# A change to a kernel

A Trainium2 kernel in raw Bass. Each change is traced through the code before it is run; then its result is given, and at the end why.

## The inputs

From the reference program:

~~~python
kernel_name = 'mk_audio_tower_d1_tok_audfeat2048_r4_778e33'
~~~

The reference program's inputs, by name, type and shape:

~~~text
x: float32 [64, 125, 64]
L0_tok_W: float32 [1024, 512]
L0_tok_b: float32 [512]
L0_tok_g1: float32 [1024]
L0_tok_b1: float32 [1024]
L0_tok_g2: float32 [512]
L0_tok_b2: float32 [512]
L0_attn_w_gate: float32 [2816, 512]
L0_attn_g_gate: float32 [512]
L0_attn_w_down: float32 [512, 1408]
L0_attn_g_down: float32 [1408]
L0_ffn_router_w: float32 [32, 512]
L0_ffn_w_gate: float32 [32, 512, 192]
L0_ffn_w_up: float32 [32, 512, 192]
L0_ffn_w_down: float32 [32, 192, 512]
~~~

## The kernel

This version passes the check below. Parts that the changes do not touch are left out, as marked.

~~~python
import concourse.bass as bass
from concourse import mybir
from contextlib import ExitStack
F32 = mybir.dt.float32
F32R = mybir.dt.float32r
BF16 = mybir.dt.bfloat16
F16 = mybir.dt.float16
I32 = mybir.dt.int32
ALU = mybir.AluOpType
ACT = mybir.ActivationFunctionType
AX = mybir.AxisListType
NB, NPATCH, TIN, FEAT = 64, 7, 16, 64
TOK = NB * NPATCH
NG, G = 4, TOK // 4
KIN = TIN * FEAT
KC = KIN // 128
D = 512
DC = D // 128
I1 = 1408
IC = I1 // 128
NE, TOPK, IE = 32, 8, 192
P = 128
# ... lines 23 to 37 stand in the diff
    eng.wait_ge(sem, value)
class Step:
    def __init__(self, k, u, first=False, last=False):
        self.k, self.u, self.first, self.last = k, u, first, last
    def upto(self, d):
        return U * self.k + (self.u + d + 1)
    def tile(self, d):
        return U * self.k + (self.u + d)
    def slot(self, d, n):
# ... lines 47 to 52 stand in the diff
        return isinstance(self.k, int) and self.u + d < 0
    def beyond(self, d):
        return self.last and self.u + d >= U
def steps_from(eng, more_i, more_ready):
# ... lines 57 to 70 stand in the diff
        def sb(name, shape, dt):
            return ctx.enter_context(nc.sbuf_tensor(name, shape, dt))
        def sem(name):
            return ctx.enter_context(nc.semaphore(name))
        big = sb("big", [128, 22 * D], F32)
        w_in_raw = big[:, :].rearrange("p (b d) -> p b d", b=22)
        vec_row = big[0:1, 0:4 * D]
        at = [0]
        def late(cols, dt=F32):
# ... lines 80 to 89 stand in the diff
        spare = [0]
        def after(cols):
            spare[0] += cols
            assert spare[0] <= DC * I1
# ... lines 94 to 117 stand in the diff
        h = sb("h", [G, NG, D], F32)
        h_work = sb("h_work", [G, 2, D], F32)
        q1_t = sb("q1_t", [128, DC, TOK], BF16)
        bias_bc = sb("bias_bc", [G, D], F32)
# ... lines 122 to 124 left out
        gdn_bc = sb("gdn_bc", [G, I1], F32)
# ... lines 126 to 133 left out
        abs_sum = sb("abs_sum", [128, 8 + DC], F32)
        abs_tot = sb("abs_tot", [128, 2], F32)
        zeros = sb("zeros", [128, ROW], F32)
# ... lines 137 to 139 left out
        ident = sb("ident", [128, 128], F32)
        ident16 = sb("ident16", [128, 128], BF16)
        ident_h = sb("ident_h", [128, 128], F16)
# ... lines 143 to 146 left out
        before = sb("before", [G, NG, TOK], BF16)
        rw_t = sb("rw_t", [128, DC, NE], F32)
# ... lines 149 to 166 left out
        iota_e16 = sb("iota_e16", [NE, 1], F16)
        iota_t = sb("iota_t", [NE, NT], F32)
        before_e = sb("before_e", [NE, NE], F32)
        ones16 = sb("ones16", [NE, 128], F16)
        neg16 = sb("neg16", [1, NE], F16)
        rank_pm = sb("rank_pm", [NE, TOK], F32)
        t_a = sb("t_a", [NE, NT], F32)
        t_b = sb("t_b", [NE, NT], F32)
        t_c = sb("t_c", [NE, NT], F32)
        owner = sb("owner", [NE, NT], F16)
        shift = sb("shift", [NE, NT], F16)
# ... lines 178 to 185 stand in the diff
        hit = sb("hit", [128, TOK], F16)
        idx_f = sb("idx_f", [128, 4], F32)
        idx = sb("idx", [128, 4], I32)
# ... lines 189 to 191 left out
        def bank(b, n=1):
            return ps[:, b:b + n, :].rearrange("p b c -> p (b c)")
        def q2t_parts(g):
            b = 6 if g < 3 else 0
            return ((0, 9), bank(b)), ((9, IC), bank(b + 1))
        def q1t_part(g):
            return ps[:, (4, 4, 7, 6)[g], 0:DC * G // 2]
        def z_bank(g):
            return bank(7 if g < 3 else 2)[0:G, :]
        def low_half(t):
            return t.bitcast(F16)[:, 0::2]
# ... lines 203 to 218 stand in the diff
        ld_patch = sem("ld_patch")
# ... lines 220 to 227 stand in the diff
        ld_part1 = [sem(f"ld_part1_{g}") for g in range(NG)]
        dve_chain = sem("dve_chain")
        pool_chain = sem("pool_chain")
        root_ready = sem("root_ready")
        root_done = sem("root_done")
        consts = sem("consts")
# ... lines 234 to 250 left out
        wt_ready = sem("wt_ready")
        wd_ready = sem("wd_ready")
# ... lines 253 to 263 left out
        q2t_done = sem("q2t_done")
# ... lines 265 to 275 left out
        rows_out = sem("rows_out")
        sums_ready = sem("sums_ready")
# ... lines 278 to 292 left out
        idx_ready = sem("idx_ready")
        add_ready = sem("add_ready")
        gu_done = sem("gu_done")
        xt_done = sem("xt_done")
# ... lines 297 to 313 stand in the diff
        DOWN_PART = [0, 3, 6, 9, 11]
        win_v = w_in.rearrange("p (b d) -> p b d", b=22)
        wdown_v = w_down.rearrange("p (c d) -> p c d", c=IC)
# ... lines 317 to 319 left out
        def store(eng, g, done):
            eng.wait_ge(fin_ready, g + 1)
            eng.dma_start(out_v[g * G:(g + 1) * G, :], part[0][:, g, :]).then_inc(done, 16)
        @block.sync
        def _(sp):
            def load_x(g):
                sp.dma_start(xt[:, g, :], x[g * G:(g + 1) * G, :]).then_inc(ld_x[g], 16)
            def load_down_piece(m):
                a, b = DOWN_PART[m], DOWN_PART[m + 1]
                sp.dma_start(w_down_raw[:, a:b, :], wdown_v[:, a:b, :]).then_inc(ld_wdown[m], 16)
            load_x(0)
            for n in range(2):
                sp.dma_start(raw_flat[:, n * 4 * D:(n + 1) * 4 * D],
                             w_tok.rearrange("(p c) n -> p (c n)", c=KC)[:, n * 4 * D:(n + 1) * 4 * D]
# ... lines 334 to 344 left out
            load_in_piece(3)
            for m in range(4):
                load_down_piece(m)
# ... lines 348 to 416 stand in the diff
        @block.gpsimd
        def _(pool):
            chain = [0]
            def link(ins):
                chain[0] += 1
                ins.then_inc(pool_chain, 1)
                pool.wait_ge(pool_chain, chain[0])
            link(nc.gpsimd.memset(ones[:, :], 1.0))
            link(nc.gpsimd.memset(ident[:, :], 0.0))
            link(nc.gpsimd.affine_select(out=ident[:, :], in_=ident[:, :], compare_op=ALU.not_equal, fill=1.0,
                                         base=0, pattern=[[-1, 128]], channel_multiplier=1))
            link(nc.gpsimd.tensor_copy(ident16[:, :], ident[:, :]))
            nc.gpsimd.tensor_copy(ident_h[:, :], ident[:, :])
# ... lines 430 to 434 left out
            nc.gpsimd.memset(zeros[:, :], 0.0).then_inc(consts, 1)
# ... lines 436 to 443 left out
            def affine(g):
# ... lines 445 to 447 left out
                link(nc.gpsimd.tensor_tensor(h[:, g, :], h[:, g, :], g2_bc[:, :], ALU.mult))
                nc.gpsimd.tensor_tensor(h[:, g, :], h[:, g, :], b2_bc[:, :], ALU.add).then_inc(affine_ready, 1)
            def down_gain(g):
# ... lines 451 to 453 left out
                if g >= 2:
                    pool.wait_ge(q2t_done, g - 1)
                nc.gpsimd.tensor_tensor(swg[:, g % 2, :], swi[:, g % 2, :], gdn_bc[:, :], ALU.mult).then_inc(swg_ready, 1)
            root()
            link(nc.gpsimd.memset(before[:, :, :], 1.0))
            nc.gpsimd.affine_select(out=before[:, :, :], in_=before[:, :, :], compare_op=ALU.is_gt, fill=-1.0,
                                    base=0, pattern=[[-G, NG], [1, TOK]], channel_multiplier=-1).then_inc(consts, 1)
            link(nc.gpsimd.memset(before_e[:, :], 1.0))
            nc.gpsimd.affine_select(out=before_e[:, :], in_=before_e[:, :], compare_op=ALU.is_gt, fill=0.0,
                                    base=0, pattern=[[1, NE]], channel_multiplier=-1).then_inc(consts, 1)
# ... lines 464 to 470 stand in the diff
            def levels_down(m):
                if m == 0:
                    pool.wait_ge(tot_read, 2)
                w = w_down_raw[:, DOWN_PART[m]:DOWN_PART[m + 1], :]
                nc.gpsimd.tensor_scalar(w, w, wscale[:, 1:2], MAGIC, ALU.mult, ALU.add).then_inc(pool_level_ready, 1)
# ... lines 476 to 496 left out
            def gather(st, d):
                if st.beyond(d):
                    return
                s = st.slot(d, 4)
                pool.wait_ge(idx_ready, st.upto(d))
# ... lines 502 to 509 stand in the diff
                s, n = st.slot(d, 4), st.slot(d, 2)
                pool.wait_ge(y_ready, st.upto(d))
                pool.wait_ge(add_ready, st.upto(d))
                wait(pool, added[n], st.added(d - 2))
# ... lines 514 to 520 stand in the diff
            for st in steps_from(pool, more_i, more_ready):
                gather(st, 3)
                scatter(st, -1)
            scatter(Step(st.k, U - 1), 0)
        @block.scalar
        def _(act):
            act.dma_start(vec_row, vecs.rearrange("(a n) -> a n", a=1)).then_inc(ld_vec, 16)
            act.dma_start(gb_c[:, :], gb1).then_inc(ld_patch, 16)
            def spread(n):
                act.wait_ge(bc_done, n + 1)
                dst = (bias_bc, g2_bc, b2_bc, gin_bc)[n]
                nc.scalar.activation(dst[:, :], bank(2 + n)[0:G, :], ACT.Copy).then_inc(bc_ready, 1)
            def patch_half(g):
# ... lines 534 to 538 left out
                for c in range(KC // 2):
                    last = nc.scalar.activation(patch_t[g % 2][:, c, :], patch_bank(g, c), ACT.Identity,
                                                scale=gb_c[:, c:c + 1], bias=gb_c[:, KC + c:KC + c + 1])
# ... lines 542 to 555 left out
            def abs_down(m):
# ... lines 557 to 559 left out
                nc.scalar.activation(junk[:, 0:(b - a) * D], w_down_raw[:, a:b, :].rearrange("p c d -> p (c d)"), ACT.Abs,
                                     accum_out=abs_sum[:, 8 + m:9 + m]).then_inc(abs_down_ready, 1)
            def copy_q1t(g):
                act.wait_ge(q1t_done, g + 1)
                nc.scalar.activation(q1_t[:, :, g * G:(g + 1) * G],
                                     q1t_part(g).bitcast(F16).rearrange("p (c t) -> p c t", c=DC),
                                     ACT.Identity, scale=1024.0, bias=unshift[:, 0:1]).then_inc(q1t_ready, 1)
            def sign_in(n):
                act.wait_ge(level_ready, n + 1)
                nc.scalar.activation(w_t4[:, :, 2 * n * 128:(2 * n + 2) * 128].rearrange("p c (b q) -> p b c q", b=2),
                                     w_in_raw[:, 2 * n:2 * n + 2, :].rearrange("p b (c q) -> p b c q", c=DC), ACT.Sign,
                                     bias=neg_magic[:, 0:1]).then_inc(wt_ready, 1)
            def sign_down(m):
                act.wait_ge(pool_level_ready, m + 1)
                a, b = DOWN_PART[m], DOWN_PART[m + 1]
                nc.scalar.activation(wd_t[:, a:b, :], w_down_raw[:, a:b, :], ACT.Sign, bias=neg_magic[:, 0:1]
                                     ).then_inc(wd_ready, 1)
            def silu1(g):
# ... lines 578 to 581 left out
                nc.scalar.activation(swi[:, g % 2, :], bank(0, 3)[0:G, 0:I1], ACT.Silu, scale=deq[:, g:g + 1]
                                     ).then_inc(sig_ready, 1)
            act.wait_ge(consts, 1)
            prepare(0, ACT.Silu)
# ... lines 586 to 614 left out
            def square2(g):
                act.wait_ge(swi_ready, g + 1)
                scrap(ssq2_ready, g + 1)
                nc.scalar.activation(junk[0:G, 0:I1], swi[:, g % 2, :], ACT.Square, accum_out=ssq[:, 4 + g:5 + g]
                                     ).then_inc(ssq2_ready, 1)
            def scale2(g):
                act.wait_ge(fscale_ready, g + 1)
                nc.scalar.activation(swg[:, g % 2, :], swg[:, g % 2, :], ACT.Identity, scale=fscale[:, g:g + 1],
                                     bias=magic[0:G, 0:1]).then_inc(scaled_ready, 1)
            def copy_q2t(g):
                act.wait_ge(q2t_done, g + 1)
                if g:
                    act.wait_ge(q2t_ready, g)
                for (a, b), src in q2t_parts(g):
                    last = nc.scalar.activation(q2_t[:, a:b, g * G:(g + 1) * G],
                                                src[:, 0:(b - a) * G // 2].bitcast(F16).rearrange("p (c t) -> p c t", t=G),
                                                ACT.Identity, scale=1024.0, bias=unshift[:, 0:1])
                last.then_inc(q2t_ready, 1)
            def copy_xrt(g):
# ... lines 634 to 636 left out
                nc.scalar.activation(xr_t[:, g % 2, :, :], bank(3 + g % 2)[:, 0:DC * G].rearrange("p (c t) -> p c t", c=DC),
                                     ACT.Copy).then_inc(xrt_ready, 1)
# ... lines 639 to 663 left out
            nc.scalar.activation(mask_pm[:, :], bank(7)[0:NE, 0:TOK // 2].bitcast(BF16), ACT.Identity, scale=2.0,
                                 bias=minus_one[0:NE, 0:1]).then_inc(flip_ready, 1)
            prepare(2, ACT.Silu)
            def x_turned(st, d):
                if st.beyond(d):
                    return
                act.wait_ge(xt_done, st.upto(d))
                wait(act, gu_done, st.upto(d - 2))
                nc.scalar.activation(x_t[:, st.slot(d, 2), :, :],
                                     bank(2 + st.slot(d, 2)).rearrange("p (c t) -> p c t", c=4), ACT.Copy
                                     ).then_inc(xt_ready, 1)
            def y_out(st, d):
                if st.early(d):
                    return
# ... lines 678 to 689 stand in the diff
            for g in (1, 3):
                store(act, g, act_out_done)
            act.wait_ge(act_out_done, 16 * 2)
        @block.tensor
        def _(pe):
            def transpose_patch(g):
# ... lines 696 to 699 left out
                for c in range(KC):
                    last = nc.tensor.transpose(patch_bank(g, c), xt[:, g, c::KC], ident[0:G, 0:G])
# ... lines 702 to 722 left out
            def transpose_q1(g):
# ... lines 724 to 731 left out
                for c in range(DC):
                    last = nc.tensor.transpose(q1t_part(g)[:, c * G // 2:(c + 1) * G // 2].bitcast(F16),
                                               low_half(h_work[:, g % 2, c * 128:(c + 1) * 128]), ident_h[0:G, 0:G])
                last.then_inc(q1t_done, 1)
            def total(which):
                if which == 0:
                    pe.wait_ge(abs_in_ready, 8)
                else:
                    pe.wait_ge(abs_down_ready, DC)
# ... lines 741 to 757 left out
            def products(g, half_):
                for a in range(0, I1, 512):
                    w = min(512, I1 - a)
                    if g == 0:
                        pe.wait_ge(wt_ready, -(-(half_ * I1 + a + w) // 256))
                    for c in range(DC):
# ... lines 764 to 767 left out
            def transpose_q2(g):
# ... lines 769 to 773 left out
                for (a, b), dst in q2t_parts(g):
                    if a and g in (1, 2):
                        pe.wait_ge(z_read, g)
                    for c in range(a, b):
                        last = nc.tensor.transpose(dst[:, (c - a) * G // 2:(c - a + 1) * G // 2].bitcast(F16),
                                                   low_half(swg[:, g % 2, c * 128:(c + 1) * 128]), ident_h[0:G, 0:G])
                last.then_inc(q2t_done, 1)
            def mlp_out(g, between=None):
                pe.wait_ge(q2t_ready, g + 1)
                if g == 0:
                    pe.wait_ge(wd_ready, DC)
                for c in range(IC):
                    if between is not None and c == IC // 2:
                        transpose_q2(between)
                    last = nc.tensor.matmul(z_bank(g), q2_t[:, c, g * G:(g + 1) * G], wd_t[:, c, :],
                                            start=c == 0, stop=c == IC - 1)
                last.then_inc(z_done, 1)
            def transpose_row(g):
# ... lines 792 to 794 left out
                for c in range(DC):
                    last = nc.tensor.transpose(bank(3 + g % 2)[:, c * G:(c + 1) * G], rows[:, g, c * 128:(c + 1) * 128],
                                               ident[0:G, 0:G])
                last.then_inc(xrt_done, 1)
            def logits_product(g):
# ... lines 800 to 804 left out
                for c in range(DC):
                    last = nc.tensor.matmul(bank(5 + g % 2)[0:G, 0:NE], xr_t[:, g % 2, c, :], rw_t[:, c, :], start=c == 0, stop=c == DC - 1)
                last.then_inc(logit_done, 1)
            pe.wait_ge(consts, 1)
# ... lines 809 to 846 left out
            logits_product(0)
            logits_product(1)
            transpose_row(2)
# ... lines 850 to 856 stand in the diff
                nc.tensor.transpose(bank(7)[0:NE, g * G // 2:(g + 1) * G // 2].bitcast(BF16), mask[:, g, :],
                                    ident16[0:G, 0:G])
                last = nc.tensor.matmul(bank(0)[0:NE, 0:TOK], mask[:, g, :], before[:, g, :], start=False, stop=g == NG - 1)
            last.then_inc(rank_done, 1)
            def place_row(st, d, b=7):
# ... lines 862 to 864 left out
                wait(pe, idx_ready, st.upto(d - 1))
                if isinstance(t, int):
                    pick = ident16[0:NE, t:t + 1]
                else:
                    pick = owner[:, bass.ds(t, 1)]
# ... lines 870 to 909 stand in the diff
                             ).then_inc(place_done, 1)
            for t in (1, 2):
                nc.tensor.matmul(bank(3 + t)[:, 0:TOK], ident16[0:NE, t:t + 1].broadcast_to([NE, 128]), place[:, :],
# ... lines 913 to 922 left out
            pe.wait_ge(idx_ready, 3)
            pe.wait_ge(table_ready, 1)
            for st in steps_from(pe, more_i, more_ready):
                place_row(st, 3)
# ... lines 927 to 933 stand in the diff
            chain = [0]
            def link(ins):
                chain[0] += 1
                ins.then_inc(dve_chain, 1)
                dve.wait_ge(dve_chain, chain[0])
            def moments(src, n, slot=0):
# ... lines 940 to 942 left out
                link(nc.vector.bn_aggr(mv[:, slot, :], stats[:, 0:n // 512, :].rearrange("p c s -> p (c s)")))
            powers = [0]
            def power(src, scale, eps):
                return get_power(ask_power(src, scale, eps))
            def ask_power(src, scale, eps):
                n = powers[0]
                powers[0] += 1
                nc.vector.tensor_scalar(root_in[:, n:n + 1], src, scale, eps, ALU.mult, ALU.add).then_inc(root_ready, 1)
# ... lines 951 to 954 left out
            def norm_patch(g):
# ... lines 956 to 958 left out
                nc.vector.tensor_scalar(xt[:, g, :], xt[:, g, :], mv[:, 0, 0:1], rstd[:, 0:1], ALU.subtract, ALU.mult
                                        ).then_inc(xhat_ready, 1)
            def patch_half(g):
# ... lines 962 to 966 left out
                for c in range(KC // 2, KC):
                    last = nc.vector.tensor_scalar(patch_t[g % 2][:, c, :], patch_bank(g, c), gb_c[:, c:c + 1],
                                                   gb_c[:, KC + c:KC + c + 1], ALU.mult, ALU.add)
                last.then_inc(patch_dve, 1)
            def quant_scale(which, g, norm):
                n = 4 * which + g
                link(nc.vector.tensor_scalar(amax[:, n:n + 1], amax[:, n:n + 1], norm[:, 0:1], EPS5, ALU.mult, ALU.max))
                link(nc.vector.reciprocal(qscale[:, :], amax[:, n:n + 1]))
                return nc.vector.tensor_scalar(fscale[:, g:g + 1], qscale[:, :], 127.0, norm[:, 0:1], ALU.mult, ALU.mult)
            def token_sum(g):
# ... lines 977 to 979 left out
                nc.vector.tensor_tensor(h[:, g, :], bank(2 + g % 2)[0:G, :], bias_bc[:, :], ALU.add).then_inc(tok_read, 1)
            def token_norm(g):
# ... lines 982 to 984 left out
                nc.vector.tensor_scalar(h[:, g, :], h[:, g, :], mv[:, 0, 0:1], rstd[:, 0:1], ALU.subtract, ALU.mult
                                        ).then_inc(norm_ready, 1)
            def quantise1(g):
# ... lines 988 to 995 left out
                link(nc.vector.scalar_tensor_tensor(work, h[:, g, :], mv[:, 0, 0:1], gin_bc[:, :], ALU.subtract, ALU.mult))
                link(nc.vector.tensor_reduce(amax[:, g:g + 1], work, AX.X, ALU.max, apply_absolute_value=True))
                link(quant_scale(0, g, get_power(n)))
                nc.vector.tensor_scalar(work, work, fscale[:, g:g + 1], QUANT_MAGIC, ALU.mult, ALU.add).then_inc(q1_ready, 1)
            def weight_scale(which, size, nth):
                dve.wait_ge(tot_done, nth)
                w = slice(which, which + 1)
                link(nc.vector.tensor_reduce(abs_tot[:, w], bank(5)[:, ABS_COLS[which]], AX.X, ALU.add))
                link(nc.vector.tensor_scalar(wmean[:, w], abs_tot[:, w], 1.0 / size, EPS5, ALU.mult, ALU.max))
# ... lines 1005 to 1009 left out
            def levels(n):
                w = w_in_raw[:, 2 * n:2 * n + 2, :]
                nc.vector.tensor_scalar(w, w, wscale[:, 0:1], MAGIC, ALU.mult, ALU.add).then_inc(level_ready, 1)
# ... lines 1013 to 1018 left out
            dve.wait_ge(consts, 1)
# ... lines 1020 to 1055 left out
            def factor2(g):
                n = 4 + g
                dve.wait_ge(swg_ready, g + 1)
                link(nc.vector.tensor_reduce(amax[:, n:n + 1], swg[:, g % 2, :], AX.X, ALU.max, apply_absolute_value=True))
                quant_scale(1, g, get_power(norm2[g])).then_inc(fscale_ready, 1)
            def residual(g):
                dve.wait_ge(z_done, g + 1)
                link(nc.vector.tensor_scalar(deq2[:, :], amax[:, 4 + g:5 + g], 1.0 / 127.0, wmean[0:G, 1:2],
                                             ALU.mult, ALU.mult))
                nc.vector.scalar_tensor_tensor(h[:, g, :], z_bank(g), deq2[:, 0:1], h[:, g, :], ALU.mult, ALU.add
# ... lines 1066 to 1070 left out
            def row(g, n):
                nc.vector.tensor_scalar(rows[:, g, 0:D], h[:, g, :], mv[:, g, 0:1], get_power(n), ALU.subtract, ALU.mult
                                        ).then_inc(row_ready, 1)
            def top(g):
# ... lines 1075 to 1079 left out
                nc.vector.tensor_scalar(neg_max[:, g:g + 1], top8[:, 0:1], -1.0, None, ALU.mult).then_inc(max_ready, 1)
# ... lines 1081 to 1105 left out
            def picked_weights():
# ... lines 1107 to 1109 left out
                for g in range(NG):
                    last = nc.vector.scalar_tensor_tensor(picked[:, g, :], expo[:, g, :], esum[:, g:g + 1], mask[:, g, :],
                                                          ALU.mult, ALU.mult, accum_out=psum8[:, g:g + 1])
                link(last)
                link(nc.vector.reciprocal(psum8[:, :], psum8[:, :]))
                for g in range(NG):
                    last = nc.vector.tensor_scalar(rows[:, g, D:ROW], picked[:, g, :], psum8[:, g:g + 1], None, ALU.mult)
# ... lines 1117 to 1119 left out
            rank = bank(0)[0:NE, 0:TOK]
            nc.vector.tensor_scalar(count[:, :], rank[:, 0:1], -1.0, -2.0 * P, ALU.mult, ALU.add).then_inc(count_ready, 1)
            dve.wait_ge(flip_ready, 1)
            link(nc.vector.scalar_tensor_tensor(rank_pm[:, :], rank, float(P), mask_pm[:, :], ALU.add, ALU.mult))
            dve.wait_ge(count_ready, 1)
            nc.vector.scalar_tensor_tensor(place[:, :], rank_pm[:, :], count[:, 0:1], trow[0:NE, :], ALU.add, ALU.add
                                           ).then_inc(place_ready, 1)
            def find(st, d, b=7):
                if st.beyond(d):
                    return
# ... lines 1130 to 1139 stand in the diff
                    dve.wait_ge(added[st.slot(0, 2)], st.added(-4))
                nc.vector.tensor_copy(add_idx[:, s:s + 1], idx[:, s:s + 1]).then_inc(add_ready, 1)
            zero = Step(0, 0)
            find(zero, 0)
            link(nc.vector.tensor_scalar(n_over[:, :], count[:, :], 0.0, None, ALU.is_gt))
            link(nc.vector.scalar_tensor_tensor(n_over[:, :], count[:, :], float(P), n_over[:, :], ALU.is_gt, ALU.add))
            nc.vector.scalar_tensor_tensor(n_over[:, :], count[:, :], 2.0 * P, n_over[:, :], ALU.is_gt, ALU.add
                                           ).then_inc(over_ready, 1)
            find(zero, 1, 4)
# ... lines 1149 to 1155 stand in the diff
            link(nc.vector.tensor_scalar(t_b[:, :], t_a[:, :], 0.0, None, ALU.is_ge))
            link(nc.vector.scalar_tensor_tensor(t_b[:, :], t_a[:, :], n_over[:, 0:1], t_b[:, :], ALU.is_lt, ALU.mult))
            link(nc.vector.tensor_scalar(t_c[:, :], iota_t[:, :], iota_e[:, 0:1], None, ALU.is_equal))
            link(nc.vector.tensor_tensor(t_c[:, :], t_c[:, :], t_b[:, :], ALU.add))
            link(nc.vector.tensor_copy(owner[:, :], t_c[:, :]))
            link(nc.vector.scalar_tensor_tensor(t_b[:, :], t_a[:, :], 1.0, t_b[:, :], ALU.add, ALU.mult))
            link(nc.vector.tensor_scalar(t_b[:, :], t_b[:, :], 2.0 * P, None, ALU.mult))
            nc.vector.scalar_tensor_tensor(shift[:, :], t_c[:, :], -FAR, t_b[:, :], ALU.mult, ALU.add
                                           ).then_inc(owner_ready, 1)
            dve.wait_ge(tables_done, 1)
            link(nc.vector.tensor_scalar(slots2[:, :], bank(1)[:, 0:NT], iota_far[:, 0:1], None, ALU.add))
            nc.vector.tensor_copy(owner_row[:, :], bank(1)[0:1, NT:2 * NT]).then_inc(table_ready, 1)
            dve.wait_ge(table_ready, 1)
            for st in steps_from(dve, more_i, more_ready):
                t, s = st.tile(0), st.slot(0, 4)
                if isinstance(t, int):
                    gate = got[:, s, D + t:D + t + 1]
# ... lines 1173 to 1188 stand in the diff
                dve.wait_ge(ld_part1[g], 16)
# ... lines 1190 to 1195 stand in the diff
        "in_vecs": np.concatenate([b_tok, g2, b2, g_in]),
        "in_gb1": np.concatenate([g1.reshape(128, KC), b1.reshape(128, KC)], axis=1),
        "in_mlp_w_in": w_in.reshape(22, 128, DC, 128).transpose(3, 0, 2, 1).reshape(128, 22 * D),
# ... lines 1199 to 1207 stand in the diff
         "L0_ffn_w_down"]
def kernel(**inputs):
    import concourse.bacc as bacc
    import numpy as np
# ... lines 1212 to 1214 left out
    for name, a in laid_out(*[np.asarray(inputs[n]) for n in _ARGS]).items():
        arrays[name] = np.ascontiguousarray(a)
        args.append(nc.dram_tensor(name, a.shape, mybir.dt.from_np(a.dtype), kind="ExternalInput").ap())
    out = nc.dram_tensor("out_0", (NB, NPATCH, D), F32, kind="ExternalOutput").ap()
    program(nc, *args, out)
    r = run_bass_kernel_spmd(nc, [arrays], core_ids=[0])
    return r.results[0]["out_0"]
~~~

## The check

Each version is built for the chip and then run in the instruction-level simulator with its race detector on. The run must end, and the outputs must be finite and agree with the reference within bounds. A version can fail by a data race, a semaphore race, a deadlock, NaN or inf, wrong values, a read of memory that it has not written, or a refusal by the build. The simulator fills memory that was never written with NaN and refuses most reads of bytes that still belong to an earlier tile.

## Change 1, to the kernel above

~~~diff
--- before.py
+++ after.py
@@ -23,15 +23,18 @@
 NT = 64
 ROW = D + NE
 ROWS = P + TOK
-IH = IE // 2
-WG = 2 * 4 * IE
-WCOLS = WG + 2 * D
+IB = IE - P
+WG = 2 * DC * IE
+WCOLS = WG + D
+PAIR = 2 * WCOLS + D
 MAGIC = 1.5 * 2.0 ** 23
 QUANT_MAGIC = MAGIC + 0x3E00
 FAR = 1024.0
-U = 4
+NO_TOKEN = 1024
+U = 8
 EPS6, EPS5 = 1e-6, 1e-5
 N_ROOTS = 6 * NG
+HS = 2
 def wait(eng, sem, value):
     if isinstance(value, int) and value <= 0:
         return
@@ -47,6 +50,8 @@
         return (self.u + d) % n
     def landed(self, d, each=16):
         return each * self.k + each * ((self.u + d) // U + 1)
+    def gathered(self, d):
+        return 16 * (U // 4) * self.k + 16 * ((self.u + d) // 4 + 1)
     def added(self, d):
         return 16 * (U // 2) * self.k + 16 * ((self.u + d) // 2 + 1)
     def early(self, d):
@@ -57,14 +62,14 @@
     for u in range(U):
         yield Step(0, u, first=True)
     eng.wait_ge(more_ready, 1)
-    last = eng.value_load(more_i[0:1, 0:1], min_val=0, max_val=7) + (NE // U - 1)
+    last = eng.value_load(more_i[0:1, 0:1], min_val=0, max_val=4) + (NE // U - 1)
     with eng.Fori(1, last) as k:
         for u in range(U):
             yield Step(k, u)
     for u in range(U):
         yield Step(last, u, last=True)
-def program(nc, x, w_tok, vecs, gb1, w_in, w_down, g_down, w_router, we_gate, we_up, we_down, out):
-    rows_dram = nc.dram_tensor("token_rows", (ROWS, ROW), F32).ap()
+def program(nc, x, w_tok, vecs, gb1, w_in, w_down, g_down, w_router, we_main, we_rest, out):
+    rows_dram = nc.dram_tensor("token_rows", (TOK, ROW), F32).ap()
     acc_dram = [nc.dram_tensor(f"sum{n}", (ROWS, D), F32).ap() for n in range(2)]
     ctx = ExitStack()
     with ctx:
@@ -80,10 +85,11 @@
             at[0] += cols
             return big[:, at[0] - cols:at[0]].bitcast(dt) if dt != F32 else big[:, at[0] - cols:at[0]]
         rows = late(NG * ROW)[0:G, :].rearrange("p (g r) -> p g r", g=NG)
-        got = late(4 * ROW).rearrange("p (s r) -> p s r", s=4)
         mask_pm = late(TOK)[0:NE, :]
+        lent = late(2 * I1)
+        swg = lent[0:G, :].rearrange("p (s i) -> p s i", s=2)
+        got = lent[:, 0:4 * ROW].rearrange("p (s r) -> p s r", s=4)
         assert at[0] <= 11 * D
-        swg = big[0:G, 11 * D:11 * D + 2 * I1].rearrange("p (s i) -> p s i", s=2)
         w_t = sb("w_t", [128, DC * 2 * I1], BF16)
         w_t4 = w_t[:, :].rearrange("p (c o) -> p c o", c=DC)
         w_t32 = w_t[:, :].bitcast(F32)
@@ -94,24 +100,21 @@
             return w_t32[:, spare[0] - cols:spare[0]]
         xr_t = after(2 * DC * G).rearrange("p (s c t) -> p s c t", s=2, c=DC)
         x_t = after(2 * DC * P).rearrange("p (s c t) -> p s c t", s=2, c=DC)
-        h_t = after(2 * 2 * P)[0:IH, :].rearrange("p (s c t) -> p s c t", s=2, c=2)
-        hid = after(2 * IE).rearrange("p (s i) -> p s i", s=2)
-        sg = after(IE)
+        h_t = after(HS * 2 * P).rearrange("p (s c t) -> p s c t", s=HS, c=2)
+        sg = after(2 * P).rearrange("p (c t) -> p c t", c=2)
         y = after(4 * D).rearrange("p (s d) -> p s d", s=4)
         place = after(TOK // 2).bitcast(F16)[0:NE, :]
         wd_t = sb("wd_t", [128, IC, D], BF16)
-        ring = sb("ring", [128, 4, WCOLS], F32)
-        ring_flat = ring[:, :, :].rearrange("p s c -> p (s c)")
+        ring_flat = sb("ring", [128, PAIR + IC * D], F32)
         xt = ring_flat[0:G, 0:NG * KIN].rearrange("p (g k) -> p g k", g=NG)
-        w_down_raw = ring_flat[:, 4 * WCOLS - IC * D:4 * WCOLS].rearrange("p (c d) -> p c d", c=IC)
-        part = [ring_flat[0:G, n * WCOLS:n * WCOLS + NG * D].rearrange("p (g d) -> p g d", g=NG) for n in range(2)]
-        raw = sb("raw", [128, 2, WCOLS], F32)
-        raw_flat = raw[:, :, :].rearrange("p s c -> p (s c)")
+        w_down_raw = ring_flat[:, PAIR:PAIR + IC * D].rearrange("p (c d) -> p c d", c=IC)
+        part = [ring_flat[0:G, n * NG * D:(n + 1) * NG * D].rearrange("p (g d) -> p g d", g=NG) for n in range(2)]
+        raw_flat = sb("raw", [128, PAIR], F32)
         wtok_raw = raw_flat[:, 0:KC * D].rearrange("p (c n) -> p c n", c=KC)
         swi = raw_flat[0:G, 0:2 * I1].rearrange("p (s i) -> p s i", s=2)
-        first_slot = [ring[:, n, :] for n in range(4)]
-        loop_slot = [big[:, 11 * D + 2 * I1:11 * D + 2 * I1 + WCOLS], raw[:, 0, :], raw[:, 1, :],
-                     big[:, 11 * D:11 * D + WG]]
+        pairs = [ring_flat[:, 0:PAIR], big[:, 11 * D:11 * D + PAIR], ring_flat[:, PAIR:2 * PAIR], raw_flat[:, 0:PAIR]]
+        slots = [pairs[u // 2][:, u % 2 * WCOLS:(u % 2 + 1) * WCOLS] for u in range(U)]
+        slot_rest = [pairs[u // 2][u % 2 * IB:(u % 2 + 1) * IB, 2 * WCOLS:PAIR] for u in range(U)]
         turned = sb("turned", [128, IC * TOK // 2], F32)
         patch_t = [turned[:, n * KC * G:(n + 1) * KC * G].rearrange("p (b t) -> p b t", b=KC) for n in range(2)]
         q2_t = turned[:, :].bitcast(BF16).rearrange("p (c t) -> p c t", c=IC)
@@ -178,8 +181,10 @@
         owner_row = sb("owner_row", [1, NT], I32)
         moref = sb("moref", [1, 1], F32)
         more_i = sb("more_i", [1, 1], I32)
-        trow = sb("trow", [128, TOK], F16)
-        iota_p = sb("iota_p", [128, 1], F32)
+        trow = sb("trow", [NE, TOK], F16)
+        token = sb("token", [128, TOK], F16)
+        trash = sb("trash", [128, 1], F32)
+        gate_w = sb("gate_w", [128, 4], F32)
         iota_p2 = sb("iota_p2", [128, 1], F32)
         iota_far = sb("iota_far", [128, 1], F32)
         slots2 = sb("slots2", [128, NT], F32)
@@ -203,16 +208,8 @@
         def patch_bank(g, c):
             b = (0, 6)[g % 2]
             return ps[:, b + c // 4, (c % 4) * G:(c % 4 + 1) * G]
-        def gate_up_of(slot):
-            return slot[:, 0:WG].rearrange("p (n c i) -> p n c i", n=2, c=4)
-        def down_of(slot):
-            return slot[0:IH, WG:WCOLS].rearrange("p (c d) -> p c d", c=2)
-        def slot_of(st, d):
-            u = (st.u + d) % U
-            return first_slot[u] if isinstance(st.k, int) and st.u + d < U else loop_slot[u]
-        def down_slot_of(st, d):
-            u = (st.u + d) % U
-            return first_slot[u] if u == U - 1 else slot_of(st, d)
+        def rest_rows(st, d):
+            return slice((st.u + d) % 2 * IB, ((st.u + d) % 2 + 1) * IB)
         ld_x = [sem(f"ld_x{g}") for g in range(NG)]
         ld_wtok = [sem(f"ld_wtok{n}") for n in range(2)]
         ld_vec = sem("ld_vec")
@@ -220,8 +217,7 @@
         ld_late = sem("ld_late")
         ld_win = [sem(f"ld_win{n}") for n in range(4)]
         ld_wdown = [sem(f"ld_wdown{n}") for n in range(DC)]
-        ld_gu = [sem(f"ld_gu{n}") for n in range(U)]
-        ld_dn = [sem(f"ld_dn{n}") for n in range(U)]
+        ld_we = [sem(f"ld_we{n}") for n in range(U)]
         ld_got = [sem(f"ld_got{n}") for n in range(4)]
         added = [sem(f"added{n}") for n in range(2)]
         ld_part0 = sem("ld_part0")
@@ -297,17 +293,12 @@
         xt_ready = sem("xt_ready")
         silu_ready = sem("silu_ready")
         hid_ready = sem("hid_ready")
-        ht_done = sem("ht_done")
-        ht_ready = sem("ht_ready")
         y_done = sem("y_done")
         y_ready = sem("y_ready")
         fin_ready = sem("fin_ready")
         out_done = sem("out_done")
         act_out_done = sem("act_out_done")
         block = ctx.enter_context(nc.Block())
-        we_gate_v = we_gate.rearrange("e (p c) i -> e p (c i)", c=4)
-        we_up_v = we_up.rearrange("e (p c) i -> e p (c i)", c=4)
-        we_down_v = we_down.rearrange("e (p c) d -> e p (c d)", c=2)
         ABS_COLS = (slice(0, 8), slice(8, 8 + DC))
         ABS_PART = [0, 3, 6, 9, 11, 14, 17, 20, 22]
         WIN_PART = [0, 6, 11, 17, 22]
@@ -348,69 +339,55 @@
             sp.dma_start(gdn_bc[:, :], bcast(g_down, I1)).then_inc(ld_late, 16)
             sp.dma_start(rw_t[:, :, :], w_router.rearrange("p (c e) -> p c e", c=DC)).then_inc(ld_late, 16)
             sp.wait_ge(consts, 1)
-            sp.dma_start(rows_dram[0:P, :], zeros[:, :]).then_inc(rows_out, 16)
             for n in range(2):
-                sp.dma_start(acc_dram[n][0:P, :], zeros[:, 0:D]).then_inc(sums_ready, 16)
+                sp.dma_start(acc_dram[n][TOK:ROWS, :], zeros[:, 0:D]).then_inc(sums_ready, 16)
             for g in range(NG):
-                sp.dma_start(acc_dram[1][P + g * G:P + (g + 1) * G, :], zeros[0:G, 0:D]).then_inc(sums_ready, 16)
-            def load_gate_up(slot, e, u):
-                sp.dma_start(slot[:, 0:WG // 2], we_gate_v[e, :, :]).then_inc(ld_gu[u], 16)
-                sp.dma_start(slot[:, WG // 2:WG], we_up_v[e, :, :]).then_inc(ld_gu[u], 16)
-            def load_down(slot, e, u):
-                sp.dma_start(slot[0:IH, WG:WCOLS], we_down_v[e, :, :]).then_inc(ld_dn[u], 16)
-            def load_expert(t):
-                slot = first_slot[t] if t < U else loop_slot[t % U]
-                load_gate_up(slot, t, t % U)
-                if t < 2 * U - 1:
-                    load_down(slot, t, t % U)
+                sp.dma_start(acc_dram[1][g * G:(g + 1) * G, :], zeros[0:G, 0:D]).then_inc(sums_ready, 16)
+            def load_expert(e, u):
+                sp.dma_start(slots[u], we_main[e, :, :]).then_inc(ld_we[u], 16)
+                sp.dma_start(slot_rest[u], we_rest[e, :, :]).then_inc(ld_we[u], 16)
             sp.wait_ge(t1_done, NG)
-            load_expert(0)
-            sp.wait_ge(wd_ready, 1)
-            load_expert(1)
+            load_expert(0, 0)
+            load_expert(1, 1)
+            sp.wait_ge(wt_ready, 11)
+            load_expert(2, 2)
+            load_expert(3, 3)
             sp.wait_ge(wd_ready, DC)
-            load_expert(2)
-            load_expert(3)
-            sp.wait_ge(wt_ready, 11)
-            sp.wait_ge(ld_gu[0], 32)
-            sp.wait_ge(ld_dn[0], 16)
-            load_expert(4)
+            load_expert(4, 4)
+            load_expert(5, 5)
             sp.wait_ge(swg_ready, NG)
             sp.wait_ge(ssq2_ready, NG)
-            for t in (5, 6):
-                sp.wait_ge(ld_gu[t % U], 32)
-                sp.wait_ge(ld_dn[t % U], 16)
-                load_expert(t)
-            sp.wait_ge(q2t_done, NG)
-            sp.wait_ge(ld_gu[3], 32)
-            load_expert(7)
+            load_expert(6, 6)
+            load_expert(7, 7)
             for g in range(NG):
                 sp.wait_ge(row_ready, g + 1)
-                sp.dma_start(rows_dram[P + g * G:P + (g + 1) * G, 0:D], rows[:, g, 0:D]).then_inc(rows_out, 16)
+                sp.dma_start(rows_dram[g * G:(g + 1) * G, 0:D], rows[:, g, 0:D]).then_inc(rows_out, 16)
             sp.wait_ge(gate_ready, 1)
-            sp.dma_start(rows_dram[P:ROWS, :].rearrange("(g p) r -> p g r", g=NG)[:, :, D:ROW], rows[:, :, D:ROW]
+            sp.dma_start(rows_dram[:, :].rearrange("(g p) r -> p g r", g=NG)[:, :, D:ROW], rows[:, :, D:ROW]
                          ).then_inc(rows_out, 16)
             for g in range(NG):
-                sp.dma_start(acc_dram[0][P + g * G:P + (g + 1) * G, :], h[:, g, :]).then_inc(sums_ready, 16)
+                sp.dma_start(acc_dram[0][g * G:(g + 1) * G, :], h[:, g, :]).then_inc(sums_ready, 16)
             sp.wait_ge(table_ready, 1)
             sp.wait_ge(more_ready, 1)
-            last = sp.value_load(more_i[0:1, 0:1], min_val=0, max_val=7) + (NE // U - 1)
-            sp.wait_ge(y_done, U)
-            load_down(first_slot[U - 1], 2 * U - 1, U - 1)
+            last = sp.value_load(more_i[0:1, 0:1], min_val=0, max_val=4) + (NE // U - 1)
             with sp.Fori(1, last) as k:
                 for u in range(U):
-                    st = Step(k, u)
+                    st = Step(k - 1, u)
                     e = sp.value_load(owner_row[0:1, bass.ds(st.tile(U), 1)], min_val=0, max_val=NE - 1)
-                    sp.wait_ge(gu_done, st.upto(0))
-                    load_gate_up(loop_slot[u], bass.ds(e, 1), u)
                     sp.wait_ge(y_done, st.upto(0))
-                    load_down(first_slot[u] if u == U - 1 else loop_slot[u], bass.ds(e, 1), u)
+                    load_expert(bass.ds(e, 1), u)
+            for u in range(U):
+                st = Step(last - 1, u)
+                e = sp.value_load(owner_row[0:1, bass.ds(st.tile(U), 1)], min_val=0, max_val=NE - 1)
+                sp.wait_ge(y_done, st.upto(0))
+                load_expert(bass.ds(e, 1), u)
             end = Step(last, U - 1)
             sp.wait_ge(added[0], end.added(-1))
             for g in range(NG):
-                sp.dma_start(part[0][:, g, :], acc_dram[0][P + g * G:P + (g + 1) * G, :]).then_inc(ld_part0, 16)
+                sp.dma_start(part[0][:, g, :], acc_dram[0][g * G:(g + 1) * G, :]).then_inc(ld_part0, 16)
             sp.wait_ge(added[1], end.added(0))
             for g in range(NG):
-                sp.dma_start(part[1][:, g, :], acc_dram[1][P + g * G:P + (g + 1) * G, :]).then_inc(ld_part1[g], 16)
+                sp.dma_start(part[1][:, g, :], acc_dram[1][g * G:(g + 1) * G, :]).then_inc(ld_part1[g], 16)
             for g in (0, 2):
                 store(sp, g, out_done)
             sp.wait_ge(out_done, 16 * 2)
@@ -464,7 +441,8 @@
             nc.gpsimd.memset(ones16[:, :], 1.0).then_inc(consts, 1)
             nc.gpsimd.memset(neg16[:, :], -1.0).then_inc(consts, 1)
             for t, pattern, base, mult in ((iota_e, [[0, 1]], 0, 1), (iota_e16, [[0, 1]], 0, 1), (iota_t, [[1, NT]], 0, 0),
-                                           (trow, [[1, TOK]], P, 0), (iota_p, [[0, 1]], 0, 1), (iota_p2, [[0, 1]], 0, 2),
+                                           (trow, [[1, TOK]], P, 0), (trash, [[0, 1]], TOK, 1), (token, [[1, TOK]], -NO_TOKEN, 0),
+                                           (iota_p2, [[0, 1]], 0, 2),
                                            (iota_far, [[0, 1]], int(FAR), 2)):
                 nc.gpsimd.iota(t[:, :], pattern=pattern, base=base, channel_multiplier=mult,
                                allow_small_or_imprecise_dtypes=True).then_inc(consts, 1)
@@ -502,8 +480,8 @@
                 wait(pool, hid_ready, st.upto(d - 4))
                 pool.sem_inc(gather_go, 1)
                 nc.gpsimd.indirect_dma_start(got[:, s, :], None, rows_dram[:, :],
-                                             bass.IndirectOffsetOnAxis(ap=idx[:, s:s + 1], axis=0)
-                                             ).then_inc(ld_got[s], 16)
+                                             bass.IndirectOffsetOnAxis(ap=idx[:, s:s + 1], axis=0),
+                                             bounds_check=TOK - 1, oob_is_err=False).then_inc(ld_got[s], 16)
             def scatter(st, d):
                 if st.early(d):
                     return
@@ -514,7 +492,7 @@
                 pool.sem_inc(scatter_go, 1)
                 nc.gpsimd.indirect_dma_start(acc_dram[n][:, :], bass.IndirectOffsetOnAxis(ap=add_idx[:, s:s + 1], axis=0),
                                              y[:, s, :], None, compute_op=ALU.add).then_inc(added[n], 16)
-            pool.wait_ge(rows_out, 16 * (NG + 2))
+            pool.wait_ge(rows_out, 16 * (NG + 1))
             for d in range(3):
                 gather(Step(0, 0), d)
             pool.wait_ge(sums_ready, 16 * (2 * NG + 2))
@@ -678,12 +656,14 @@
                 act.wait_ge(y_done, st.upto(d))
                 if not st.early(d - 4):
                     act.wait_ge(added[st.slot(d, 2)], st.added(d - 4))
-                nc.scalar.activation(y[:, st.slot(d, 4), :], bank(4 + st.slot(d, 2)), ACT.Copy).then_inc(y_ready, 1)
+                nc.scalar.activation(y[:, st.slot(d, 4), :], bank(4 + st.slot(d, 2)), ACT.Identity,
+                                     scale=gate_w[:, st.slot(d, 4):st.slot(d, 4) + 1]).then_inc(y_ready, 1)
             x_turned(Step(0, 0), 0)
             for st in steps_from(act, more_i, more_ready):
                 act.wait_ge(gu_done, st.upto(0))
                 wait(act, hid_ready, st.upto(-1))
-                nc.scalar.activation(sg[:, :], bank(st.slot(0, 2))[:, 0:IE], ACT.Silu).then_inc(silu_ready, 1)
+                nc.scalar.activation(sg[:, 0, :], bank(st.slot(0, 2))[:, 0:P], ACT.Silu)
+                nc.scalar.activation(sg[IB:P, 1, :], bank(st.slot(0, 2))[0:IB, 2 * P:3 * P], ACT.Silu).then_inc(silu_ready, 1)
                 x_turned(st, 1)
                 y_out(st, -1)
             y_out(Step(st.k, U - 1), 0)
@@ -850,7 +830,7 @@
             transpose_row(3)
             logits_product(2)
             logits_product(3)
-            pe.wait_ge(consts, 12)
+            pe.wait_ge(consts, 13)
             nc.tensor.matmul(bank(0)[0:NE, 0:TOK], neg16[:, :], trow[0:1, :], start=True, stop=False)
             for g in range(NG):
                 pe.wait_ge(mask_ready, g + 1)
@@ -870,40 +850,34 @@
                 nc.tensor.matmul(bank(b)[:, 0:TOK], pick.broadcast_to([NE, 128]), place[:, :], start=True, stop=True
                                  ).then_inc(place_done, 1)
             def gate_up(st):
-                wg = gate_up_of(slot_of(st, 0))
+                wg = slots[st.u][:, 0:WG].rearrange("p (c o) -> p c o", c=DC)
                 pe.wait_ge(xt_ready, st.upto(0))
-                pe.wait_ge(ld_gu[st.u], st.landed(0, 32))
+                pe.wait_ge(ld_we[st.u], st.landed(0, 32))
                 wait(pe, hid_ready, st.upto(-2))
-                dst = bank(st.slot(0, 2))[:, 0:2 * IE].rearrange("p (n i) -> p n i", n=2)
-                for c in range(4):
-                    last = nc.tensor.matmul(dst, x_t[:, st.slot(0, 2), c, :], wg[:, :, c, :], start=c == 0, stop=c == 3)
+                for o in range(0, 3 * P, P):
+                    for c in range(DC):
+                        last = nc.tensor.matmul(bank(st.slot(0, 2))[:, o:o + P], wg[:, c, o:o + P], x_t[:, st.slot(0, 2), c, :],
+                                                start=c == 0, stop=c == DC - 1)
                 last.then_inc(gu_done, 1)
             def transpose_x(st, d):
                 if st.beyond(d):
                     return
                 s = st.slot(d, 4)
-                pe.wait_ge(ld_got[s], st.landed(d))
+                pe.wait_ge(ld_got[s], st.gathered(d))
                 wait(pe, xt_ready, st.upto(d - 2))
                 for c in range(4):
-                    last = nc.tensor.transpose(bank(2 + st.slot(d, 2))[:, c * P:(c + 1) * P], got[:, s, c:D:4], ident[:, :])
+                    last = nc.tensor.transpose(bank(2 + st.slot(d, 2))[:, c * P:(c + 1) * P], got[:, s, c * P:(c + 1) * P], ident[:, :])
                 last.then_inc(xt_done, 1)
             def down(st, d):
                 if st.early(d):
                     return
-                wd = down_of(down_slot_of(st, d))
-                pe.wait_ge(ht_ready, st.upto(d))
-                pe.wait_ge(ld_dn[st.slot(d, U)], st.landed(d))
+                u, rest = (st.u + d) % U, rest_rows(st, d)
+                pe.wait_ge(hid_ready, st.upto(d))
                 wait(pe, y_ready, st.upto(d - 2))
-                for c in range(2):
-                    last = nc.tensor.matmul(bank(4 + st.slot(d, 2)), h_t[:, st.slot(d, 2), c, :], wd[:, c, :],
-                                            start=c == 0, stop=c == 1)
-                last.then_inc(y_done, 1)
-            def transpose_h(st):
-                pe.wait_ge(hid_ready, st.upto(0))
-                wait(pe, ht_ready, st.upto(-1))
-                for c in range(2):
-                    last = nc.tensor.transpose(bank(6)[0:IH, c * P:(c + 1) * P], hid[:, st.slot(0, 2), c::2], ident[:, :])
-                last.then_inc(ht_done, 1)
+                nc.tensor.matmul(bank(4 + st.slot(d, 2)), h_t[:, st.slot(d, HS), 0, :], slots[u][:, WG:WCOLS],
+                                 start=True, stop=False)
+                nc.tensor.matmul(bank(4 + st.slot(d, 2)), h_t[rest, st.slot(d, HS), 1, :], slot_rest[u],
+                                 start=False, stop=True).then_inc(y_done, 1)
             zero = Step(0, 0)
             pe.wait_ge(place_ready, 1)
             nc.tensor.matmul(bank(7)[:, 0:TOK], ident16[0:NE, 0:1].broadcast_to([NE, 128]), place[:, :], start=True, stop=True
@@ -927,7 +901,6 @@
                 gate_up(st)
                 transpose_x(st, 1)
                 down(st, -1)
-                transpose_h(st)
             down(Step(st.k, U - 1), 0)
         @block.vector
         def _(dve):
@@ -1130,10 +1103,11 @@
                 t, s = st.tile(d), st.slot(d, 4)
                 mine = iota_p2[:, 0:1] if isinstance(t, int) else slots2[:, bass.ds(t, 1)]
                 dve.wait_ge(place_done, st.upto(d))
-                nc.vector.scalar_tensor_tensor(hit[:, :], bank(b)[:, 0:TOK], mine, trow[:, :], ALU.is_equal, ALU.mult,
+                nc.vector.scalar_tensor_tensor(hit[:, :], bank(b)[:, 0:TOK], mine, token[:, :], ALU.is_equal, ALU.mult,
                                                accum_out=idx_f[:, s:s + 1]).then_inc(hit_ready, 1)
                 dve.wait_ge(hit_ready, st.upto(d))
-                nc.vector.tensor_scalar(idx[:, s:s + 1], idx_f[:, s:s + 1], iota_p[:, 0:1], None, ALU.max).then_inc(idx_ready, 1)
+                nc.vector.tensor_scalar(idx[:, s:s + 1], idx_f[:, s:s + 1], float(NO_TOKEN), trash[:, 0:1], ALU.add, ALU.min
+                                        ).then_inc(idx_ready, 1)
             def keep(st):
                 s = st.slot(0, 4)
                 if not st.early(-4):
@@ -1149,7 +1123,7 @@
             find(zero, 2, 5)
             dve.wait_ge(start_done, 1)
             link(nc.vector.tensor_scalar(start[:, :], bank(6)[0:NE, 0:1], float(NE), None, ALU.add))
-            link(nc.vector.tensor_scalar(moref[:, :], bank(6)[0:1, 1:2], 0.25, 0.375, ALU.mult, ALU.add))
+            link(nc.vector.tensor_scalar(moref[:, :], bank(6)[0:1, 1:2], 0.125, 0.4375, ALU.mult, ALU.add))
             link(nc.vector.tensor_scalar(moref[:, :], moref[:, :], MAGIC, -MAGIC, ALU.add, ALU.add))
             nc.vector.tensor_copy(more_i[:, :], moref[:, :]).then_inc(more_ready, 1)
             link(nc.vector.tensor_scalar(t_a[:, :], iota_t[:, :], start[:, 0:1], None, ALU.subtract))
@@ -1173,16 +1147,15 @@
                 else:
                     e = dve.value_load(owner_row[0:1, bass.ds(t, 1)], min_val=0, max_val=NE - 1)
                     gate = got[:, s, bass.ds(e + D, 1)]
+                dve.wait_ge(ld_got[s], st.gathered(0))
+                wait(dve, y_ready, st.upto(-4))
+                nc.vector.tensor_copy(gate_w[:, s:s + 1], gate)
                 dve.wait_ge(silu_ready, st.upto(0))
-                dve.wait_ge(ld_got[s], st.landed(0))
-                wait(dve, ht_done, st.upto(-2))
-                nc.vector.scalar_tensor_tensor(hid[:, st.slot(0, 2), :], bank(st.slot(0, 2))[:, IE:2 * IE], gate, sg[:, :],
-                                               ALU.mult, ALU.mult).then_inc(hid_ready, 1)
+                wait(dve, y_done, st.upto(-HS))
+                nc.vector.tensor_tensor(h_t[:, st.slot(0, HS), 0, :], bank(st.slot(0, 2))[:, P:2 * P], sg[:, 0, :], ALU.mult)
+                nc.vector.tensor_tensor(h_t[rest_rows(st, 0), st.slot(0, HS), 1, :], bank(st.slot(0, 2))[IB:P, 2 * P:3 * P],
+                                        sg[IB:P, 1, :], ALU.mult).then_inc(hid_ready, 1)
                 find(st, 3)
-                dve.wait_ge(ht_done, st.upto(0))
-                wait(dve, y_done, st.upto(-2))
-                nc.vector.tensor_copy(h_t[:, st.slot(0, 2), :, :], bank(6)[0:IH, 0:2 * P].rearrange("p (c t) -> p c t", c=2)
-                                      ).then_inc(ht_ready, 1)
                 keep(st)
             dve.wait_ge(ld_part0, 16 * NG)
             for g in range(NG):
@@ -1190,6 +1163,8 @@
                 nc.vector.tensor_tensor(part[0][:, g, :], part[0][:, g, :], part[1][:, g, :], ALU.add).then_inc(fin_ready, 1)
 def laid_out(x, w_tok, b_tok, g1, b1, g2, b2, w_in, g_in, w_down, g_down, w_router, we_gate, we_up, we_down):
     import numpy as np
+    blocks = np.concatenate([we_gate[:, :, :P], we_up[:, :, :P], we_gate[:, :, P:], we_up[:, :, P:]], axis=2)
+    main = [blocks.reshape(NE, DC, P, 2 * IE).transpose(0, 2, 1, 3).reshape(NE, P, WG), we_down[:, :P, :]]
     return {
         "in_x": x[:, 0:NPATCH * TIN, :].reshape(TOK, KIN),
         "in_tok_w": w_tok,
@@ -1199,9 +1174,8 @@
         "in_mlp_w_down": w_down.T.reshape(IC, 128, D).transpose(1, 0, 2).reshape(128, IC * D),
         "in_mlp_g_down": g_down,
         "in_router_w": w_router.T.reshape(DC, 128, NE).transpose(1, 0, 2).reshape(128, DC * NE),
-        "in_ffn_w_gate": we_gate,
-        "in_ffn_w_up": we_up,
-        "in_ffn_w_down": we_down,
+        "in_ffn_main": np.concatenate(main, axis=2),
+        "in_ffn_rest": we_down[:, P:, :],
     }
 _ARGS = ["x", "L0_tok_W", "L0_tok_b", "L0_tok_g1", "L0_tok_b1", "L0_tok_g2", "L0_tok_b2", "L0_attn_w_gate",
          "L0_attn_g_gate", "L0_attn_w_down", "L0_attn_g_down", "L0_ffn_router_w", "L0_ffn_w_gate", "L0_ffn_w_up",
~~~

### Trace

1. The diff, hunk by hunk.
   - Constants: `IB`=64, `WG`=1536, `WCOLS`=2048, `PAIR`=4608, `U`=8, `HS`=2.
   - `gathered` is new, and the `more_i` bound becomes 4.
   - `rows_dram` loses its P leading rows. The spare accumulator rows move to `TOK:ROWS`.
   - `swg` and `got` now share `lent` inside `big`. `hid` goes, and `sg` and `h_t` are reshaped.
   - `ring`, `raw` and the weight slots become four pairs.
   - `token`, `trash` and `gate_w` are new; `iota_p` goes.
   - `ld_we` replaces `ld_gu`/`ld_dn`; `ht_done` and `ht_ready` go.
   - SP loads are rewritten. Pool changes its iotas, gather bounds and `rows_out` count. ACT changes silu and the y scale.
   - PE emits gate/up already transposed and splits down at 128+64. DVE changes find, the gate copy and the h product. Host layout changes.

2. Space. Ring is 4608+11·512=10240 columns, the old 4·2560. Raw falls from 5120 to 4608. `late` takes 2176+448+2816=5440, under 5632, and `got` needs 2176 of the 2816. `after` takes 896+1024+512+256+2048+224=4960, under 5632. `token` adds 896 B where raw frees 2048 B. No shortage.

3. Do slots overlap live data?
   - `pairs[0]` is ring 0:4608. It holds `xt` (0:4096) and ends where `w_down_raw` starts, so `sp.wait_ge(t1_done, NG)` covers experts 0 and 1.
   - `pairs[1]` is big 5632:10240, after `wt_ready` 11, by which every sign pass has read `w_in_raw`.
   - `pairs[2]` is ring 4608:9216, after `wd_ready` DC.
   - `pairs[3]` is raw, after `swg_ready` and `ssq2_ready` NG, the visible last readers of `swi`.
   - Rest blocks of an even/odd pair share columns but use partitions 0:64 and 64:128.

4. `swg` now lies over w_in blocks 5 to 10. Could Pool write before the signs read them? Pool's wait lines are left out, but `swi` needs both product halves, and `products(0, 1)` waits up to `wt_ready` 11. `got` overlays `swg`; its first gather waits `rows_out` 16·5, hence every row, residual and q2 transpose. The SP emits four row DMAs and one gate DMA, exactly five. Closed.

5. Loads in the loop. For k=1, u=0, `Step(0,0)`: tile(8)=8 and `y_done`≥1, so slot 0 is reloaded after tile 0's down. Middle, k=3, u=5: tile 29, `y_done`≥22. The tail uses `Step(last-1,u)`, so with last=3 it loads 24..31. Maximum last is 4+3=7, giving tile 63 within `NT`. PE waits `landed(0,32)`=32(k+1); both DMAs are included. Reloading follows `y_done`, which follows that wait, so no two loads of one slot are in flight together.

6. Extra groups: n·0.125+0.4375 rounds 0→0, 1→1, 8→1, 9→2. That is the ceiling. For a padded tile, `owner` and `shift` columns are zero, the compared row is 0 and the target is at least 1024, so nothing matches.

7. Index. `token` holds t−1024, from −1024 to −577, exact in F16. A match gives t after +1024; no match gives 1024, clipped by `trash` to 448+p. Every t≤447 passes the min. `trow` still serves only `[0:NE]` and `[0:1]` in the printed uses. Counts: zeros, before, before_e, ones16, neg16 and eight iotas make 13, matching PE's wait; DVE sees `token` only after `place_done`, which follows it.

8. Gather with out-of-range rows. Index 448+p exceeds `TOK - 1`, so those rows of `got` are not fetched. Is NaN read? `big` was filled on all 128 partitions by the w_in loads, and levels leave values near 1.26e7; `swg` leaves finite values as well. A bad x of 1e7 gives h near 1e14, y near 1e14 to 1e15, and a bad gate adds 1e7: about 1e22, finite in fp32. Identity transposes leave the finite garbage in its own token, so other tokens are untouched. These rows scatter to 448+p, which the final loads never read. Later stale rows are old tokens or still that first fill, also finite.

9. Scatter: trash rows are distinct within one DMA, maximum 575 under 576 rows. Both accumulators get zeros there, and `sums_ready` totals 2+4+4=10 DMAs, as awaited. Successive adds to one accumulator wait `added(d - 2)`. The Trainium skill warns that accumulating DMAs lose overlapped writes; this wait prevents that.

10. Slot counts: with U=8, `gathered` for tile 8k+u is 16(2k+u//4+1). Tile 5 gives 32 on `ld_got[1]`; tile 8 gives 48 on slot 0. Correct. `added` uses U//2=4 per step, also correct.

11. Gate/up. Host blocks are gate 0:128, up 0:128, gate 128:192, up 128:192, reshaped with feature c·128+p; `transpose_x` uses contiguous c blocks, which agrees. Three groups share a bank: does a later start destroy the first? The skill says `first_mm` clears bits, not data, over the bank, and each group has finished before the next begins. Values survive.

12. ACT writes `sg[IB:P, 1, :]` from PSUM partitions 0:64. Start quadrants 0 and 64 differ only between input and output. DVE then reads PSUM `[IB:P]` and `sg[IB:P]`, equal starts with one PSUM input, and writes h rows 0:64 or 64:128 by parity. The down operands both use that parity: d=−1 at u=0 gives u=7 and rows 64:128, as tile 7 was written. Unwritten halves are not read.

13. Down accumulates K=128 then K=64 in one bank. The skill warns against different row tiles writing one bank concurrently. The first matmul occupies every row group, including those of the second, so the two do not form disjoint concurrent row tiles.

14. `gate_w` has no increment of its own. DVE copies it before the `hid_ready` product in the same queue; PE's down waits `hid_ready`, and ACT waits `y_done`, so the read follows. Overwrite waits `y_ready` of tile t−4. `got` reuse waits `hid_ready` t−4, after that copy and the x transpose. `h_t` reuse waits `y_done` t−2, and `sg` reuse waits `hid_ready` t−1. `find(st, 3)` overwrites `idx` of tile t−1, whose gather DVE awaited one step earlier.

15. Cycle test at tile t: PE places t+3, runs gate_up t (needs h of t−2), turns x t+1, then down t−1. DVE needs silu t and `y_done` t−2, issued at the prior PE step. ACT's y t−1 follows that down; Pool gathers t+3 after find and scatters t−1. No wait points to a later operation. Removed ht waits belonged to the removed bank 6 transposes.

16. At the end, `part` covers slots 0 and 1; those reads precede `end.added`. The riskiest access is reading skipped rows of `got`, closed by the earlier full fill of `big` and the unread trash rows. Remaining doubt is builder acceptance of the dynamic expressions and the 64-row operands. The forecast is a pass.

Verdict before the run: it passes the check (chance of passing: 81 in 100).

### Result

The version passed the check. It also gave the right result on a Trainium2 chip.

## Why change 1 passed

A near version failed with a data race:

~~~text
RaceCondition: Single-core race (core 0)
READ(big) without proper synchronization with prior op WRITE(big) that updates ld_got0 to 32, but this READ only waited on ld_got0 >= 16. The prior op is SDMA packets on SWDGE queue 0 (qPoolDynamic) engines 0,1,2,3,4,5,6,7,8,9,10,11,12,13,14,15 (#4 on engine 0).
Prior Instruction I-742 :  PL DMACopy out=[dt.float32@big_set+2624:[[11264, 128], [1, 544]]] in=[dt.float32@token_rows_set:[[544, 448], [1, 544]], dt.int32@idx_set:[[4, 128], [1, 1]], R[Pool_val_447_740]] queue=qPoolDynamic mode=Copy oob_is_err=False cce_op=AluOpType.bypass single_packet=False ant_dge_precooked=False  update:S[ld_got0]+=16
[cut]
~~~

From that version to this one:

~~~diff
--- before.py
+++ after.py
@@ -51,4 +51,6 @@
     def landed(self, d, each=16):
         return each * self.k + each * ((self.u + d) // U + 1)
+    def gathered(self, d):
+        return 16 * (U // 4) * self.k + 16 * ((self.u + d) // 4 + 1)
     def added(self, d):
         return 16 * (U // 2) * self.k + 16 * ((self.u + d) // 2 + 1)
@@ -862,5 +864,5 @@
                     return
                 s = st.slot(d, 4)
-                pe.wait_ge(ld_got[s], st.landed(d))
+                pe.wait_ge(ld_got[s], st.gathered(d))
                 wait(pe, xt_ready, st.upto(d - 2))
                 for c in range(4):
@@ -1146,5 +1148,5 @@
                     e = dve.value_load(owner_row[0:1, bass.ds(t, 1)], min_val=0, max_val=NE - 1)
                     gate = got[:, s, bass.ds(e + D, 1)]
-                dve.wait_ge(ld_got[s], st.landed(0))
+                dve.wait_ge(ld_got[s], st.gathered(0))
                 wait(dve, y_ready, st.upto(-4))
                 nc.vector.tensor_copy(gate_w[:, s:s + 1], gate)
~~~

The easiest break is the unroll change: `U` goes from 4 to 8 while `got` and `ld_got` keep four slots. With `U` at 4 each slot took one gather per value of `k`, so `landed(d)` counted right. At 8 it takes two.

For tile 4 (k=0, slot 0), `landed` gives 16·(4//8+1)=16, which tile 0's gather already met. `gathered` divides by 4: 16·(4//4+1)=32. Its term `16 * (U // 4) * self.k` adds 32 per value of `k`, so tile 8 needs 48.

The near version's message shows this count: I-742 writes `big` at 2624, the start of `got`, and takes `ld_got0` to 32, while the read "only waited on ld_got0 >= 16". The reader is not named; likely it is tile 4's `transpose_x`, issued before the gate copy, which had the same short wait. Both waits now use `gathered`.

The deciding rule comes from the code and the message: the wait must reach the count that this tile's own gather produces. The Trainium skill agrees that a DMA's data has landed only at its full increment. This version also ran right on the chip; the near version's chip run is not shown.

The trace in hindsight. The forecast was right. Step 10 decided it: "Tile 5 gives 32 on `ld_got[1]`; tile 8 gives 48 on slot 0" recounts correctly, though step 16 ranked the skipped rows of `got` as riskier. The simulator result settles the doubt about builder acceptance and the finite garbage of step 8; the chip's right result supports the row-tile reasoning of step 13. Steps 4, 6 and 8 rest partly on left-out lines: Pool's waits before writing `swg`, the table product, and the calls of `levels`, whose body is printed. Step 13 also infers how the K=64 matmul is tiled.

To carry over. When an unroll factor changes but a buffer ring keeps its own depth, recompute each wait on that ring's semaphores from the ring depth, and test the first tile that reuses a slot.
